# A change to a kernel

A Trainium2 kernel in raw Bass. Each change is traced through the code before it is run; then its result is given, and at the end why.

## The inputs

From the reference program:

~~~python
kernel_name = 'mk_decoder_preln_d1_seqx_r4_7512d7'
~~~

The reference program's inputs, by name, type and shape:

~~~text
x: float32 [1, 2048, 256]
ctx_1024: float32 [1, 1601, 256]
L0_attn_W1_q: float32 [64, 512]
L0_attn_W2_q: float32 [64, 512]
L0_attn_W1_k: float32 [64, 256]
L0_attn_W2_k: float32 [64, 256]
L0_attn_Wv: float32 [256, 256]
L0_attn_bv: float32 [256]
L0_attn_Wo: float32 [256, 256]
L0_attn_bo: float32 [256]
L0_xattn_Wq: float32 [256, 256]
L0_xattn_Wk: float32 [256, 256]
L0_xattn_Wv: float32 [256, 256]
L0_xattn_Wo: float32 [256, 256]
L0_xattn_bo: float32 [256]
L0_ffn_gate_query: float32 [16, 256]
L0_ffn_log_temp: float32 []
L0_ffn_w1: float32 [16, 256, 1024]
L0_ffn_b1: float32 [16, 1024]
L0_ffn_w2: float32 [16, 1024, 256]
L0_ffn_b2: float32 [16, 256]
~~~

## The kernel

This version passes the check below. Parts that the changes do not touch are left out, as marked.

~~~python
from contextlib import ExitStack
import concourse.bass as bass
import numpy as np
from concourse import mybir
F32 = mybir.dt.float32
BF16 = mybir.dt.bfloat16
U32 = mybir.dt.uint32
I32 = mybir.dt.int32
ALU = mybir.AluOpType
ACT = mybir.ActivationFunctionType
AX_X = mybir.AxisListType.X
P = 128
T = 2048
D = 256
DK = D // P
S = 1601
H = 16
DH = D // H
VW = DH + 1
VB = H * VW + (32 - VW)
VP = 288
NC = 6
TB = T // P
TILE = 512
NT = T // TILE
BPT = TILE // P
SB = -(-S // P)
SP = 1604
ST = -(-S // TILE)
E = 16
CAP = 64
FF = 1024
NSLOT = 8
NCH = P // E
CHUNK = T // NCH
NB1 = 5
NONES = 8
NG4 = 4 * NT
KEYS = [(0, 401), (401, 400), (801, 400), (1201, 400)]
EPS = 1e-5
SINK_ITERS = 6
LSCALE = 6.0 ** -0.5
BF16_ONES = float(np.array([0x3F803F80], np.uint32).view(np.float32)[0])
Q_PAIRS = [(0, 1), (0, 2), (0, 3), (1, 2), (1, 3), (2, 3)]
K_PAIRS = [(2, 3), (3, 1), (1, 2), (0, 3), (2, 0), (0, 1)]
Q_SLOTS = (0, 1, 0, 1, 2, 0)
K_SLOTS = (0, 0, 1, 1, 0, 2)
NS = len(Q_SLOTS)
W = dict(start=0.252, hungry=2.38, fed=0.0138, act_near=0.2601, max=2.2344, max_ahead=0.05, max_from=72.59,
         max_end=8.352, prep=0.7203, x=0.8092, lines=0.6125, ctx=1.4858, keys=0.045, early_ctx=0.2835,
         early_lines=9.408, early_x=5.6, ones=0.756, query=0.294, weights=0.003, late=1.5249)
def build_plan():
    quads, first = [], {}
    for kind in ("self", "cross"):
# ... lines 55 to 62 left out
    def load_x(kind, j):
        use = [(b, len(owner) + b - BPT * j) for b in range(BPT * j, BPT * j + BPT)]
        for b, u in use:
            owner.append((kind, b))
            loads_of[kind, b] = u
        return use
    def prep(j):
        use = load_x("prep", j)
        s = [("x_load", "prep", b, u) for b, u in use] + [("stats", "prep", b, u) for b, u in use] + [("carry", j)]
        for n, (b, u) in enumerate(use):
            s += [("norm", "prep", b, u)]
            if n >= 2:
                s += [("project", use[n - 2][0])]
            s += [("x_turn", "prep", b, u)]
        return s + [("project", use[-2][0]), ("project", use[-1][0]), ("carry_out", j)]
# ... lines 78 to 92 left out
    def query(j):
        use = load_x("query", j)
        s = [("x_load", "query", b, u) for b, u in use] + [("stats", "query", b, u) for b, u in use]
        for b, u in use:
            s += [("norm", "query", b, u), ("x_turn", "query", b, u)]
        return s + [("x_query", j, m) for m in range(DK)]
# ... lines 99 to 128 left out
    LAG, LAND, SWITCH = 0.15, 2.3, 0.11
# ... lines 130 to 133 left out
    def self_share(n):
        kind, j, g, i, _ = quads[n]
        return 1.0 - max(0, i - BPT * j) / BPT if kind == "self" else 1.0
    def work(step):
        kind = step[0]
# ... lines 139 to 199 left out
        if kind in ("carry", "carry_out"):
# ... lines 201 to 224 left out
        if kind in ("ctx_k", "x_query"):
# ... lines 226 to 270 left out
        if kind in ("qm_load", "qx_load"):
# ... lines 272 to 297 left out
    G_STEPS = ("ctx_k", "ctx_v", "x_turn", "project", "line_turn", "o_turn", "a_turn", "out_proj", "x_query", "max",
# ... lines 299 to 312 left out
        for engine, us, before, event, lag in work(step):
# ... lines 314 to 333 left out
    def weight(name, step):
        if name in ("scores", "pv"):
            return W["hungry"] if free["ACT"] - free["PE"] < W["act_near"] else W["fed"]
        if name == "max":
            want = (done["pv"] - W["max_from"]) / (n_quads - W["max_end"] - W["max_from"])
            return W["max"] if done["max"] < want * len(max_steps) else W["max_ahead"]
        early = ("lines_in", 1, 1) not in at
        if early and name in ("ctx", "lines", "x"):
            return W["early_" + name]
        if name == "x":
            return W["prep"] if ("lines_in", NT - 1, 1) not in at else W["x"]
        return W[name]
# ... lines 346 to 389 left out
    for s in plan:
        if s[0] in G_STEPS:
            assert s not in g_use
            g_use[s] = len(g_use)
    return plan, quads, g_use
def decoder_layer(nc, x, ctx_t, w_self, w_o, w_xq, w_xk, w_xv, w_xo, bv, bo, xbo, gate_t, log_temp, w1, b1, w2, b2, out):
    PLAN, QUADS, G_USE = build_plan()
    n_plan = len(PLAN)
    where = {s: n for n, s in enumerate(PLAN)}
    line_d = nc.dram_tensor("line_d", (2, 3, H * NC, T), BF16, kind="Internal").ap()
    xk_d = nc.dram_tensor("xk_d", (3, D, SP), BF16, kind="Internal").ap()
    xq_d = nc.dram_tensor("xq_d", (3, D, T), BF16, kind="Internal").ap()
    shift_d = nc.dram_tensor("shift_d", (NG4, 3, 4, TILE), BF16, kind="Internal").ap()
    x1_d = nc.dram_tensor("x1_d", (T, D), F32, kind="Internal").ap()
    xn_d = nc.dram_tensor("xn_d", (T, D), F32, kind="Internal").ap()
    affin_d = nc.dram_tensor("affin_d", (T, E), F32, kind="Internal").ap()
    ctx = ExitStack()
    with ctx:
        def sb(name, shape, dt=F32):
            return ctx.enter_context(nc.sbuf_tensor(name, shape, dt))
        def sem(name):
            return ctx.enter_context(nc.semaphore(name))
        self_region = sb("self_region", [P, 16896])
        k_line = self_region[:, 0:8192].bitcast(BF16).rearrange("p (a t) -> p a t", a=8)
        v_self = self_region[:, 8192:8192 + TB * VP].rearrange("p (b v) -> p b v", b=TB)
        q_line = [self_region[:, 12800 + 2048 * r:14848 + 2048 * r].bitcast(BF16).rearrange("p (a t) -> p a t", a=8)
                  for r in range(2)]
        cross_region = sb("cross_region", [P, H * SP // 2 + SB * VP])
        k_cross = cross_region[:, 0:H * SP // 2].bitcast(BF16).rearrange("p (h s) -> p h s", h=H)
        v_cross = cross_region[:, H * SP // 2:].rearrange("p (b v) -> p b v", b=SB)
        probs = sb("probs", [P, 4, 2, TILE])
# ... lines 421 to 428 left out
        even_region = sb("even_region", [P, 4096])
# ... lines 430 to 441 left out
        o_region = sb("o_region", [P, 4 * TILE])
# ... lines 443 to 453 left out
        late_region = sb("late_region", [P, 384])
# ... lines 455 to 478 left out
        ones = late_region[:, 0:P]
        tmp16 = late_region[:, P:P + 4 * E].rearrange("p (a e) -> p a e", a=4)
        temp = sb("temp", [P, 2])
        affin = logits
        affin_r = sink.rearrange("p b e -> p (b e)")
        chunk_v = o_region[:, 0:CHUNK]
        left_v = [chunk_v] + [even_region[:, CHUNK * r:CHUNK * (r + 1)] for r in range(CAP // 8 - 1)]
        best_v = o_region[:, CHUNK:CHUNK + CAP]
        best_i = o_region[:, CHUNK + CAP:CHUNK + 2 * CAP].bitcast(U32)
        best_f = o_region[:, CHUNK + 2 * CAP:CHUNK + 3 * CAP]
        cand_v = o_region[0:E, 512:512 + NCH // 2 * CAP]
        tops = o_region[0:E, 768:768 + CAP]
        best_t = o_region[0:CAP, 832:832 + P]
        over = o_region[:, 960:960 + 2 * CAP].rearrange("p (a n) -> p a n", a=2)
        shifted = [o_region[:, 1088 + 2 * CAP * r:1088 + 2 * CAP * (r + 1)] for r in range(2)]
        kept = o_region[:, 1344:1344 + CAP]
        limit = o_region[:, 1408:1416]
        counts = o_region[:, 1416:1418]
        sums = o_region[:, 1418:1422]
        need, taken, offset, left, n_here = (o_region[:, 1422 + r:1423 + r] for r in range(5))
        offset_i = o_region[:, 1428:1429].bitcast(I32)
        bit_i = o_region[:, 1430:1436].bitcast(I32)
        bits = o_region[:, 1436:1442]
        others = o_region[:, 1442:1448]
        bit_no = o_region[:, 1448:1454].bitcast(I32)
        same_expert = bo_sb[:, 0:P]
        chunks_before = bo_sb[:, P:2 * P]
        mirror = bv_sb[0:CAP, 168:168 + CAP]
        chunk_steps = late_region[:, P + 4 * E:P + 4 * E + NCH]
        chunk_base = late_region[:, P + 4 * E + NCH:P + 4 * E + NCH + 1]
        picked_affin = late_region[:, 256:256 + E // 2 * E].rearrange("p (i e) -> p i e", e=E)
        idx_gather = sb("idx_gather", [P, E // 2], U32)
        idx_scatter = sb("idx_scatter", [P, E // 2], U32)
        h_sb = [even_region[:, 0:1024], self_region[:, 0:1024]]
        h_t = [even_region[:, 1024:2048], self_region[:, 1024:2048]]
        b1_sb = [even_region[:, 2048:3072], even_region[:, 3072:4096], self_region[:, 3072:4096],
                 xb[:, :, :].rearrange("p r n -> p (r n)"), xn_t[:, :, :].rearrange("p k n -> p (k n)")[:, 0:FF]]
        x_e = [self_region[:, 2048 + D * r:2048 + D * (r + 1)] for r in range(2)]
        x_e += [w[:, k, :] for w in (wo_sb, wxq_sb, wxo_sb) for k in range(DK)]
        x_et = [self_region[:, 2560 + 256 * r:2816 + 256 * r].rearrange("p (k n) -> p k n", k=DK) for r in range(2)]
        y_e = x_e
        b2_places = [(parts_a[:, :, :].rearrange("p q t -> p (q t)").bitcast(F32), 0, 3), (wself_flat[:, 0:768], 3, 6),
                     (xn[:, :, :].rearrange("p r n -> p (r n)"), 6, 8)]
        b2_sb = [place[:, (i - first) * D:(i - first + 1) * D] for place, first, last in b2_places
                 for i in range(first, last)]
        row_no = bv_sb[:, 0:P]
# ... lines 525 to 529 left out
        mix = o_region[:, 1024:2048].rearrange("p (i n) -> p i n", i=E // 2)
        y_sum = [rest[:, D * r:D * (r + 1)] for r in range(2)]
        ps = [ctx.enter_context(nc.psum_tensor(f"scores{r}", [P, 2, TILE], F32)) for r in range(2)]
        po = ctx.enter_context(nc.psum_tensor("po", [P, TILE], F32))
        pg = [ctx.enter_context(nc.psum_tensor(f"g{r}", [P, TILE], F32)) for r in range(3)]
# ... lines 535 to 538 left out
        g_full = sem("g_full")
        g_free = sem("g_free")
        dve_step = sem("dve_step")
# ... lines 542 to 554 left out
        line_stored = [sem(f"line_stored{r}") for r in range(4)]
        lines_loaded = [sem(f"lines_loaded{j}") for j in range(NT)]
        parts_ready = sem("parts_ready")
        parts_stored = [sem(f"parts_stored{r}") for r in range(2)]
        keys_loaded = [sem(f"keys_loaded{g}") for g in range(4)]
        qm_loaded = [sem(f"qm_loaded{r}") for r in range(2)]
        qx_loaded = [sem(f"qx_loaded{r}") for r in range(2)]
        shift_split = sem("shift_split")
        shift_stored = sem("shift_stored")
        shift_loaded = [sem(f"shift_loaded{r}") for r in range(2)]
        temp_ready = sem("temp_ready")
        sink_ready = sem("sink_ready")
        sink_act = sem("sink_act")
        router_pe = sem("router_pe")
        picked = sem("picked")
        affin_stored = sem("affin_stored")
        gates_gathered = [sem(f"gates_gathered{i}") for i in range(E // 2)]
        gathered = [sem(f"gathered{i}") for i in range(E // 2)]
        b1_loaded = [sem(f"b1_loaded{r}") for r in range(NB1)]
        b2_loaded = sem("b2_loaded")
        h_turned = sem("h_turned")
        gelu_done = sem("gelu_done")
        same_ready = sem("same_ready")
        marked = sem("marked")
        pair_sums = sem("pair_sums")
        sums_read = sem("sums_read")
        placed = sem("placed")
        mixed = sem("mixed")
        merged = sem("merged")
        y_ready = sem("y_ready")
        scattered = sem("scattered")
        w1_loaded = [sem(f"w1_loaded{s}") for s in range(NSLOT)]
        w2_loaded = [sem(f"w2_loaded{s}") for s in range(NSLOT)]
        def g_at(step):
            return G_USE[step]
# ... lines 590 to 593 left out
        def count_before(test, step):
            return sum(1 for s in PLAN[:where[step]] if test(s))
# ... lines 596 to 607 left out
        for n, (kind, j, g, i, end) in enumerate(QUADS):
            last_quad[kind, j] = last_in[kind, j, g] = n
        evacs = [s for s in PLAN if s[0] == "o_evac"]
        x_stores = [sum(1 for s in joins if s[3] % 4 == r) for r in range(4)]
        evac_no = {(s[1], s[2], s[3]): n for n, s in enumerate(evacs)}
        def quad_cols(n):
            kind, j, g, i, _ = QUADS[n]
            off = max(0, i - BPT * j) * P if kind == "self" else 0
            rows = min(P, S - i * P) if kind == "cross" else P
            return off, rows
        ctx_splits = sum(1 for s in splits if s[0] == "ctx_k")
        ctx_parts = [-(-ctx_splits // 2), ctx_splits // 2]
        ctx_users = [g_at(s) for s in PLAN if s[0] in ("ctx_k", "ctx_v")]
        NG = len(G_USE)
        tail = ["col_turn", "col_back"] + [("col_sum", it) for it in range(SINK_ITERS)]
        tail += ["aff", "best_t", "cand_a", "cand_b", "limit", "sums", "tops", ("xe", 0), ("xe", 1), ("h", 0, 0), ("h", 0, 1), ("xe", 2),
                 ("h", 1, 0), ("h", 1, 1)]
        for i in range(E // 2):
            if i + 3 < E // 2:
                tail += [("xe", i + 3)]
            if i + 2 < E // 2:
                tail += [("h", i + 2, 0), ("h", i + 2, 1)]
            tail += [("y", i)]
        TG = {s: NG + n for n, s in enumerate(tail)}
        def tail_full(dve, name):
            dve.wait_ge(g_full, TG[name] + 1)
            return pg[TG[name] % 3]
        def tail_bank(pe, name):
            pe.wait_ge(g_free, TG[name] - 2)
            return pg[TG[name] % 3]
        def load_w1(eng, e):
            s = e % NSLOT
            eng.dma_start(slots[s][:, 0:2048].rearrange("p (k n) -> p k n", k=2),
                          w1[e].rearrange("(k p) n -> p k n", p=P)).then_inc(w1_loaded[s], 16)
        def load_w2(eng, e):
            s = e % NSLOT
            eng.dma_start(slots[s][:, 2048:4096].rearrange("p (k n) -> p k n", k=8),
                          w2[e].rearrange("(k p) n -> p k n", p=P)).then_inc(w2_loaded[s], 16)
        def load_line_side(eng, j, side):
            cols = slice(j * TILE, (j + 1) * TILE)
            slots_of, dst = ((Q_SLOTS, q_line[j % 2]), (K_SLOTS, k_line[:, :, cols]))[side]
            for s, part in enumerate(slots_of):
                src = line_d[side, part, :, cols].rearrange("(a e c) t -> c e a t", e=2, c=NC)
                for e in range(2):
                    eng.dma_start(dst[64 * e + s * NC:64 * e + (s + 1) * NC, :, :],
                                  src[:, e, :, :]).then_inc(lines_loaded[j], 16)
        block = ctx.enter_context(nc.Block())
        @block.sync
        def _(sp):
# ... lines 657 to 661 left out
            def plain_load(step):
# ... lines 663 to 671 left out
                if kind in ("query", "cross"):
                    us, cnt = stored[b]
                    sp.wait_ge(x_stored[us % 4], 16 * cnt)
                sp.dma_start(xb[:, r, :], src[b * P:(b + 1) * P, :]).then_inc(x_loaded[r], 16)
            for step in PLAN:
                kind = step[0]
# ... lines 678 to 684 left out
                elif kind == "stats" and step[3] == BPT:
                    for dst, src in ((wo_sb, w_o), (wxq_sb, w_xq), (wxo_sb, w_xo)):
                        sp.dma_start(dst[:, :, :], src.rearrange("(k p) n -> p k n", p=P)).then_inc(s_w["rest"], 16)
                    sp.dma_start(gate_sb[:, :, :], gate_t.rearrange("(k p) n -> p k n", p=P)).then_inc(s_w["rest"], 16)
                    for dst, src in ((bo_sb, bo), (xbo_sb, xbo)):
                        sp.dma_start(dst[:, :], src.partition_broadcast(P)).then_inc(s_w["rest"], 16)
                    sp.dma_start(temp[:, 0:1], log_temp.partition_broadcast(P)).then_inc(s_w["rest"], 16)
                elif kind in ("ctx_k", "x_query"):
# ... lines 693 to 700 left out
                    else:
                        _, j, m = step
                        dst = xq_d[:, m * P:(m + 1) * P, j * TILE:(j + 1) * TILE]
                        src = parts_q[r]
                    sp.dma_start(dst.rearrange("q p n -> p q n"), src).then_inc(parts_stored[r], 16)
                    n_parts[r] += 1
                elif kind == "keys_load":
# ... lines 708 to 710 left out
                    if gi:
                        sp.wait_ge(g_full, max(ctx_users) + 1)
                    if gi == 3:
                        for r in range(4):
# ... lines 715 to 720 left out
                elif kind in ("qm_load", "qx_load"):
# ... lines 722 to 725 left out
                    if k < 2:
                        sp.wait_ge(g_full, g_at(("line_turn", TB - 1)) + 1)
                    elif kind == "qm_load":
                        sp.wait_ge(g_full, g_at(("max", k - 2, BPT - 1, 3, ST - 1)) + 1)
                    else:
                        sp.wait_ge(scores_full, 2 * last_in["cross", (k - 2) // 4, (k - 2) % 4] + 2)
# ... lines 732 to 784 left out
            def load_b1(i):
                for e in range(2):
                    rows = slice(CAP * e, CAP * (e + 1))
                    sp.dma_start(b1_sb[i % NB1][rows, :], b1[2 * i + e].partition_broadcast(CAP)
                                 ).then_inc(b1_loaded[i % NB1], 16)
            for i in range(NB1):
                if b1_sb[i] is b1_sb[-1]:
                    sp.wait_ge(g_full, g_at(("gate", TB - 1)) + 1)
                load_b1(i)
            for r in range(2):
                sp.wait_ge(parts_stored[r], 16 * n_parts[r])
            by_parity = b2.rearrange("(i e) d -> e i d", e=2)
            for place, first, last in b2_places:
                for e in range(2):
                    rows = slice(CAP * e, CAP * (e + 1))
                    sp.dma_start(place[rows, :].rearrange("p (i n) -> p i n", n=D),
                                 by_parity[e][first:last, :].partition_broadcast(CAP)).then_inc(b2_loaded, 16)
            sp.wait_ge(router_pe, 3 + SINK_ITERS)
            sp.dma_start(affin_d.rearrange("(b p) e -> p b e", p=P), affin[:, :, :]).then_inc(affin_stored, 16)
            def next_w1(i):
                sp.wait_ge(g_free, TG["h", i, 1] + 1)
                if i + NB1 < E // 2:
                    load_b1(i + NB1)
                for e in range(2 * i + NSLOT, 2 * i + 2 + NSLOT):
                    load_w1(sp, e)
            later = (E - NSLOT) // 2
            next_w1(0)
            next_w1(1)
            for i in range(later):
                if i + 2 < later:
                    next_w1(i + 2)
                sp.wait_ge(g_free, TG["y", i] + 1)
                for e in range(2 * i + NSLOT, 2 * i + 2 + NSLOT):
                    load_w2(sp, e)
        @block.gpsimd
        def _(pool):
# ... lines 821 to 828 left out
            for step in PLAN:
# ... lines 830 to 835 left out
                elif kind == "bias":
# ... lines 837 to 840 left out
                    pool.tensor_tensor(xb[:, u % 4, :], xb[:, u % 4, :], (bo_sb if step[1] == "self" else xbo_sb)[:, :],
                                       ALU.add).then_inc(x_biased, 1)
                elif kind == "ones":
                    if step[1] == 3:
                        pool.wait_ge(g_full, max(ctx_users) + 1)
                        for r in range(2):
                            pool.wait_ge(parts_stored[r], 16 * ctx_parts[r])
# ... lines 848 to 872 left out
            pool.iota(row_no, pattern=[[1, P]], base=0, channel_multiplier=0,
                      allow_small_or_imprecise_dtypes=True).then_inc(const_ready, 1)
            pool.memset(first_half, 1.0).then_inc(const_ready, 1)
            pool.wait_ge(const_ready, 11)
            pool.affine_select(out=first_half, in_=first_half, compare_op=ALU.is_ge, fill=0.0, base=CAP - 1,
                               pattern=[[0, 1]], channel_multiplier=-1).then_inc(const_ready, 1)
            pool.wait_ge(const_ready, 12)
            pool.memset(mirror, 0.0).then_inc(const_ready, 1)
            pool.wait_ge(const_ready, 13)
            pool.affine_select(out=mirror, in_=mirror, compare_op=ALU.not_equal, fill=1.0, base=1 - CAP,
                               pattern=[[1, CAP]], channel_multiplier=1).then_inc(const_ready, 1)
            pool.wait_ge(const_ready, 14)
            pool.iota(bit_no, pattern=[[1, 6]], base=0, channel_multiplier=0).then_inc(const_ready, 1)
            pool.wait_ge(same_ready, 1)
            pool.affine_select(out=chunks_before, in_=same_expert, compare_op=ALU.is_gt, fill=0.0, base=0,
                               pattern=[[1, P]], channel_multiplier=-1).then_inc(const_ready, 1)
            pool.wait_ge(g_full, NG)
            pool.memset(attn[:, 0:P // 2], BF16_ONES).then_inc(const_ready, 1)
            pool.wait_ge(picked, 2)
            pool.wait_ge(affin_stored, 16)
            for r in range(2):
                pool.wait_ge(xn_stored[r], 16 * TB // 2)
            for r in range(4):
                pool.wait_ge(x_stored[r], 16 * x_stores[r])
            def gather_x(i):
                pool.indirect_dma_start(
                    x_e[i], None, xn_d, bass.IndirectOffsetOnAxis(idx_gather[:, i:i + 1], 0)).then_inc(gathered[i], 16)
            gather_x(0)
            gather_x(1)
            for i in range(E // 2):
                if i + 2 < E // 2:
                    gather_x(i + 2)
                pool.indirect_dma_start(
                    picked_affin[:, i, :], None, affin_d, bass.IndirectOffsetOnAxis(idx_gather[:, i:i + 1], 0)
                ).then_inc(gates_gathered[i], 16)
            pool.wait_ge(placed, 1)
            for i in range(E // 2):
                pool.wait_ge(y_ready, i + 1)
                if i:
                    pool.wait_ge(scattered, 16 * i)
                pool.indirect_dma_start(
                    out, bass.IndirectOffsetOnAxis(idx_scatter[:, i:i + 1], 0), y_e[i], None,
                    compute_op=ALU.add).then_inc(scattered, 16)
            pool.wait_ge(scattered, 16 * (E // 2))
        @block.scalar
        def _(act):
            act.wait_ge(s_w["rest"], 112)
            act.activation(temp[:, 1:2], temp[:, 0:1], ACT.Exp).then_inc(temp_ready, 1)
            for step in PLAN:
                if step[0] == "scores":
# ... lines 923 to 930 left out
                elif step[0] == "o_evac":
# ... lines 932 to 934 left out
                    if e >= 4:
                        users = [g_at(s) for s in PLAN if s[0] == "o_turn" and s[1] == evacs[e - 4][1]
                                 and s[2] // BPT == evacs[e - 4][2]]
                        act.wait_ge(g_full, max(users) + 1)
                    act.copy(o_sb[:, gi, :], po[:, :]).then_inc(o_free, 1)
                elif step == ("line_load", 0, 1):
# ... lines 941 to 948 left out
            act.wait_ge(sink_ready, 1)
            act.activation(affin[:, :, :], sink[:, :, :], ACT.Exp).then_inc(sink_act, 1)
            act.wait_ge(sink_ready, 2)
            act.activation(tmp16[:, 3, :], tmp16[:, 2, :], ACT.Ln).then_inc(sink_act, 1)
            act.wait_ge(g_free, TG["col_back"] + 1)
            act.activation(affin[:, :, :], sink[:, :, :], ACT.Exp).then_inc(sink_act, 1)
            def gelu(i):
                act.wait_ge(h_turned, i + 1)
                if i >= 2:
                    act.wait_ge(g_full, TG["y", i - 2] + 1)
                act.activation(h_t[i % 2], ps[i % 2][:, :, :].rearrange("p a b -> p (a b)"),
                               ACT.Gelu_apprx_tanh).then_inc(gelu_done, 1)
            def y_out(i):
                act.wait_ge(merged, i + 1)
                act.copy(y_e[i], po[:, 0:D]).then_inc(y_ready, 1)
# ... lines 964 to 971 left out
        def _(dve):
            steps = [0]
            def link(ins):
                steps[0] += 1
                ins.then_inc(dve_step, 1)
                dve.wait_ge(dve_step, steps[0])
            def full(step):
                dve.wait_ge(g_full, g_at(step) + 1)
                return pg[g_at(step) % 3]
            def rsqrt(y, v, t):
                yi, vi = y.bitcast(I32), v.bitcast(I32)
                link(dve.tensor_scalar(yi, vi, 1, None, ALU.logical_shift_right))
                link(dve.tensor_scalar(yi, yi, -1.0, float(0x5F3759DF), ALU.mult, ALU.add))
                for _ in range(3):
                    link(dve.tensor_tensor(t, y, y, ALU.mult))
                    link(dve.tensor_tensor(t, t, v, ALU.mult))
                    link(dve.tensor_scalar(t, t, -0.5, 1.5, ALU.mult, ALU.add))
                    link(dve.tensor_tensor(y, y, t, ALU.mult))
            def block_stats(u):
                r = u % 4
                if u >= 4 and loads[u - 4][1] != "self":
                    dve.wait_ge(xn_ready, norm_no[u - 4] + 1)
                link(dve.bn_stats(bn[:, r, :], xb[:, r, :]))
                link(dve.bn_aggr(mv[:, r, :], bn[:, r, :]))
                dve.tensor_scalar(mv[:, r, 1:2], mv[:, r, 1:2], EPS, None, ALU.add).then_inc(var_ready, 1)
            def split(src, parts, n, g_count):
                link(dve.tensor_copy(parts[:, 0, 0:n], src))
                dve.tensor_tensor(rest[:, 0:n], src, parts[:, 0, 0:n], ALU.subtract).then_inc(g_free, 1)
                dve.wait_ge(g_free, g_count)
                link(dve.tensor_copy(parts[:, 1, 0:n], rest[:, 0:n]))
                dve.tensor_tensor(parts[:, 2, 0:n], rest[:, 0:n], parts[:, 1, 0:n],
                                  ALU.subtract).then_inc(parts_ready, 1)
            def parts_free(step):
                n = splits.index(step)
                if n >= 2:
                    dve.wait_ge(parts_stored[n % 2], 16 * (n // 2))
                    dve.wait_ge(parts_ready, n)
                return n % 2
# ... lines 1010 to 1167 left out
            def col_view(ap):
                return ap.rearrange("p b e -> p e b")
            def over_experts(v):
                return v.unsqueeze(2).broadcast_to((P, TB, E))
            def over_blocks(v):
                return v.unsqueeze(1).broadcast_to((P, TB, E))
# ... lines 1174 to 1188 left out
            link(dve.tensor_tensor(sink[:, :, :], sink[:, :, :], over_experts(tmp16[:, 3, :]), ALU.subtract))
            dve.reduce_max(col, col_view(sink[:, :, :]), AX_X).then_inc(router_pe, 1)
            g = tail_full(dve, "col_turn")
            dve.reduce_max(turned[:, 1, 0:1], g[0:E, 0:P], AX_X).then_inc(g_free, 1)
            dve.wait_ge(g_free, TG["col_turn"] + 1)
            dve.tensor_scalar(turned[:, 0, :], ones[0:E, :], turned[:, 1, 0:1], None, ALU.mult).then_inc(router_pe, 1)
            g = tail_full(dve, "col_back")
            dve.tensor_tensor(sink[:, :, :], sink[:, :, :], over_blocks(g[:, 0:E]), ALU.subtract).then_inc(g_free, 1)
            dve.wait_ge(sink_act, 3)
            for it in range(SINK_ITERS):
                if it:
                    link(dve.reduce_sum(row, affin[:, :, :], AX_X))
                    link(dve.reciprocal(row, row))
                    link(dve.tensor_tensor(affin[:, :, :], affin[:, :, :], over_experts(row), ALU.mult))
                dve.reduce_sum(col, col_view(affin[:, :, :]), AX_X).then_inc(router_pe, 1)
                g = tail_full(dve, ("col_sum", it))
                dve.reciprocal(col, g[:, 0:E]).then_inc(g_free, 1)
                dve.wait_ge(g_free, TG["col_sum", it] + 1)
                last = dve.tensor_tensor(affin[:, :, :], affin[:, :, :], over_blocks(col), ALU.mult)
                if it < SINK_ITERS - 1:
                    link(last)
                else:
                    last.then_inc(router_pe, 1)
            dve.wait_ge(router_pe, 3 + SINK_ITERS)
            dve.tensor_copy(affin_r.rearrange("p (f c e) -> p c f e", f=2, e=E),
                            affin.rearrange("p (c f) e -> p c f e", f=2)).then_inc(router_pe, 1)
            dve.wait_ge(const_ready, 9)
            link(dve.reduce_sum(chunk_base, chunk_steps, AX_X))
            g = tail_full(dve, "aff")
            dve.tensor_copy(chunk_v, g[:, 0:CHUNK]).then_inc(g_free, 1)
            dve.wait_ge(g_free, TG["aff"] + 1)
            eights = [slice(8 * r, 8 * r + 8) for r in range(CAP // 8)]
            for r, eight in enumerate(eights):
# ... lines 1222 to 1225 left out
                else:
                    dve.max(best_v[:, eight], left_v[r]).then_inc(router_pe, 1)
            dve.wait_ge(router_pe, 5 + SINK_ITERS)
            def find_places(first, last):
                for r in range(first, last):
                    link(dve.max_index(best_i[:, eights[r]], best_v[:, eights[r]], left_v[r]))
# ... lines 1232 to 1235 left out
            dve.tensor_copy(cand_v, g[0:E, 0:NCH // 2 * CAP]).then_inc(g_free, 1)
            dve.wait_ge(g_free, TG["cand_a"] + 1)
            find_places(2, 3)
            g = tail_full(dve, "cand_b")
            dve.tensor_tensor(cand_v, g[0:E, 0:NCH // 2 * CAP], cand_v, ALU.max).then_inc(g_free, 1)
            dve.wait_ge(g_free, TG["cand_b"] + 1)
            for r in range(CAP // 8):
                vals = tops[:, 8 * r:8 * r + 8]
# ... lines 1244 to 1246 left out
                else:
                    dve.max(vals, cand_v).then_inc(router_pe, 1)
            find_places(3, 5)
            g = tail_full(dve, "limit")
            dve.tensor_copy(limit, g[:, 0:8]).then_inc(g_free, 1)
            dve.wait_ge(g_free, TG["limit"] + 1)
            link(dve.tensor_scalar(over[:, 0, :], best_v, limit[:, 7:8], None, ALU.is_gt))
            link(dve.tensor_scalar(over[:, 1, :], best_v, limit[:, 7:8], None, ALU.is_ge))
            dve.reduce_sum(counts, over, AX_X).then_inc(router_pe, 1)
            for r in range(2):
                link(dve.memset(shifted[r][:, 0:CAP], 0.0))
            find_places(5, 8)
            link(dve.tensor_scalar(best_f, best_i, chunk_base, None, ALU.add))
            g = tail_full(dve, "sums")
            dve.tensor_copy(sums, g[:, 0:4]).then_inc(g_free, 1)
            dve.wait_ge(g_free, TG["sums"] + 1)
            link(dve.tensor_scalar(need, sums[:, 0:1], -1.0, float(CAP), ALU.mult, ALU.add))
            link(dve.scalar_tensor_tensor(out=taken, in0=sums[:, 3:4], scalar=sums[:, 2:3], in1=need,
                                          op0=ALU.subtract, op1=ALU.min))
            link(dve.tensor_tensor(offset, sums[:, 2:3], taken, ALU.add))
            link(dve.tensor_tensor(left, need, taken, ALU.subtract))
            link(dve.scalar_tensor_tensor(out=n_here, in0=left, scalar=counts[:, 0:1], in1=counts[:, 1:2],
                                          op0=ALU.add, op1=ALU.min))
            link(dve.scalar_tensor_tensor(out=shifted[0][:, CAP:2 * CAP], in0=row_no[:, 0:CAP], scalar=n_here,
                                          in1=best_f, op0=ALU.is_lt, op1=ALU.mult))
            link(dve.tensor_copy(offset_i, offset))
            link(dve.tensor_tensor(bit_i, offset_i.broadcast_to((P, 6)), bit_no, ALU.logical_shift_right))
            link(dve.tensor_scalar(bit_i, bit_i, 1, None, ALU.bitwise_and))
            link(dve.tensor_copy(bits, bit_i))
            link(dve.tensor_scalar(others, bits, -1.0, 1.0, ALU.mult, ALU.add))
            for k in range(6):
                src, dst = shifted[k % 2], shifted[1 - k % 2]
                link(dve.tensor_scalar(kept, src[:, CAP:2 * CAP], others[:, k:k + 1], None, ALU.mult))
                last = dve.scalar_tensor_tensor(out=dst[:, CAP:2 * CAP], in0=src[:, CAP - (1 << k):2 * CAP - (1 << k)],
                                                scalar=bits[:, k:k + 1], in1=kept, op0=ALU.mult, op1=ALU.add)
                if k < 5:
                    link(last)
                else:
                    last.then_inc(router_pe, 1)
            g = tail_full(dve, "tops")
            by_pair = g[0:CAP, 0:E].rearrange("p (i e) -> p e i", e=2)
            for e in range(2):
                dve.tensor_copy(idx_gather[CAP * e:CAP * (e + 1), :], by_pair[:, e, :]).then_inc(picked, 1)
            link(dve.tensor_copy(idx_f[0:CAP, :], by_pair[:, 0, :]))
            dve.tensor_copy(idx_f[CAP:P, :], by_pair[:, 1, :]).then_inc(g_free, 1)
            dve.wait_ge(g_free, TG["tops"] + 1)
            dve.wait_ge(const_ready, 15)
            def mark_tokens():
                dve.tensor_tensor(marks, row_no.unsqueeze(1).broadcast_to((P, E // 2, P)),
                                  idx_f.unsqueeze(2).broadcast_to((P, E // 2, P)), ALU.is_equal).then_inc(marked, 1)
            def read_sums():
                dve.wait_ge(pair_sums, 2)
                link(dve.tensor_tensor(mix[:, :, 0:CAP], ps[0][:, 0, :].rearrange("p (i n) -> p i n", n=CAP),
                                       idx_f.unsqueeze(2).broadcast_to((P, E // 2, CAP)), ALU.is_equal))
                counts_of = ps[1][:, :, :].rearrange("p a b -> p (a b)").rearrange("p (i n) -> p i n", n=P)
                dve.scalar_tensor_tensor(out=unused, in0=counts_of, scalar=0.0,
                                         in1=row_no.unsqueeze(1).broadcast_to((P, E // 2, P)), op0=ALU.is_equal,
                                         op1=ALU.mult).then_inc(sums_read, 1)
            def place_rows():
                dve.wait_ge(sums_read, 1)
                link(dve.reduce_sum(again, mix[:, :, 0:CAP], AX_X))
                link(dve.reduce_max(spare, unused, AX_X))
                link(dve.tensor_scalar(again, again, first_half, None, ALU.subtract))
                link(dve.tensor_scalar(keep, again, -1.0, 1.0, ALU.mult, ALU.add))
                link(dve.tensor_tensor(mix[:, :, CAP:P], ident[:, CAP:P].unsqueeze(1).broadcast_to((P, E // 2, CAP)),
                                       keep.unsqueeze(2).broadcast_to((P, E // 2, CAP)), ALU.mult))
                link(dve.tensor_tensor(spare, spare, idx_f, ALU.subtract))
                link(dve.tensor_tensor(spare, spare, again, ALU.mult))
                dve.tensor_tensor(idx_scatter[:, :], idx_f, spare, ALU.add).then_inc(placed, 1)
            def expert_in(i):
                g = tail_full(dve, ("xe", i))
                dve.tensor_copy(x_et[i % 2], g[:, 0:DK * P].rearrange("p (k n) -> p k n", k=DK)).then_inc(g_free, 1)
            def hidden(i):
                dve.wait_ge(b1_loaded[i % NB1], 32 * (i // NB1 + 1))
                if i >= 2:
                    dve.wait_ge(h_turned, i - 1)
                for f in range(2):
                    g = tail_full(dve, ("h", i, f))
                    dve.tensor_tensor(h_sb[i % 2][:, f * TILE:(f + 1) * TILE], g[:, :],
                                      b1_sb[i % NB1][:, f * TILE:(f + 1) * TILE], ALU.add).then_inc(g_free, 1)
            def expert_out(i):
                dve.wait_ge(gates_gathered[i], 16)
                for e in range(2):
                    rows = slice(CAP * e, CAP * (e + 1))
                    last = dve.tensor_scalar(mix[rows, i, :], mix[rows, i, :],
                                             picked_affin[rows, i, 2 * i + e:2 * i + e + 1], None, ALU.mult)
                last.then_inc(mixed, 1)
                g = tail_full(dve, ("y", i))
                if i == 0:
                    dve.wait_ge(b2_loaded, 96)
                if i >= 2:
                    dve.wait_ge(merged, i - 1)
                dve.tensor_tensor(y_sum[i % 2], g[:, 0:D], b2_sb[i], ALU.add).then_inc(g_free, 1)
            mark_tokens()
            expert_in(0)
            expert_in(1)
            read_sums()
            hidden(0)
            expert_in(2)
            hidden(1)
            place_rows()
            for i in range(E // 2):
                if i + 3 < E // 2:
                    expert_in(i + 3)
                if i + 2 < E // 2:
                    hidden(i + 2)
                expert_out(i)
        @block.tensor
        def _(pe):
            def bank(step):
                n = g_at(step)
                if n >= 3:
                    pe.wait_ge(g_free, n - 2)
                return pg[n % 3]
            def after(step):
                pe.wait_ge(g_free, g_at(step) + 1)
# ... lines 1363 to 1411 left out
            def keep_busy(n, bank=ps[0][:, 0, 0:D]):
                for _ in range(n):
                    pe.matmul(bank, ident[:, :], xbo_sb[:, :], start=True, stop=True)
# ... lines 1415 to 1538 left out
            for c in range(0, NCH, 2):
                mm = pe.matmul(g[0:E, c // 2 * CAP:(c // 2 + 1) * CAP], ident[:, c * E:(c + 1) * E], best_v,
                               start=True, stop=True)
            mm.then_inc(g_full, 1)
            g = tail_bank(pe, "cand_b")
            pe.wait_ge(const_ready, 14)
            pe.wait_ge(g_free, TG["best_t"] + 1)
            for c in range(1, NCH, 2):
                mm = pe.matmul(g[0:E, c // 2 * CAP:(c // 2 + 1) * CAP], best_t[:, c * E:(c + 1) * E], mirror,
                               start=True, stop=True)
            mm.then_inc(g_full, 1)
            keep_busy(15)
            g = tail_bank(pe, "limit")
            pe.wait_ge(same_ready, 1)
            pe.wait_ge(router_pe, 6 + SINK_ITERS)
            pe.matmul(g[:, 0:8], same_expert[0:E, :], tops[:, CAP - 8:CAP], start=True, stop=True).then_inc(g_full, 1)
            keep_busy(2)
            g = tail_bank(pe, "sums")
            pe.wait_ge(const_ready, 16)
            pe.wait_ge(router_pe, 7 + SINK_ITERS)
            pe.matmul(g[:, 0:2], same_expert, counts, start=True, stop=True)
            pe.matmul(g[:, 2:4], chunks_before, counts, start=True, stop=True).then_inc(g_full, 1)
            keep_busy(17)
            g = tail_bank(pe, "tops")
            pe.wait_ge(router_pe, 8 + SINK_ITERS)
            pe.matmul(g[0:CAP, 0:E], shifted[0][:, CAP:2 * CAP], same_expert[:, 0:E], start=True, stop=True).then_inc(g_full, 1)
            pe.wait_ge(exp_done, 2 * len(QUADS))
            for i in range(E // 2):
# ... lines 1567 to 1569 left out
            def expert_in(i):
                g = tail_bank(pe, ("xe", i))
                pe.wait_ge(gathered[i], 16)
                for k in range(DK):
                    mm = pe.transpose(g[:, k * P:(k + 1) * P], x_e[i][:, k * P:(k + 1) * P], ident[:, :])
                mm.then_inc(g_full, 1)
            def hidden(i):
                for e in range(2):
                    n = 2 * i + e
                    pe.wait_ge(w1_loaded[n % NSLOT], 16 * (n // NSLOT + 1))
                pe.wait_ge(g_free, TG["xe", i] + 1)
                for f in range(2):
                    g = tail_bank(pe, ("h", i, f))
                    for k in range(DK):
                        for e in range(2):
                            w = slots[(2 * i + e) % NSLOT][:, 0:2048].rearrange("p (k n) -> p k n", k=DK)
                            mm = pe.matmul(g[CAP * e:CAP * (e + 1), :], x_et[i % 2][:, k, CAP * e:CAP * (e + 1)],
                                           w[:, k, f * TILE:(f + 1) * TILE], start=(k == 0), stop=(k == DK - 1))
                    mm.then_inc(g_full, 1)
            def turn_hidden(i):
                pe.wait_ge(g_free, TG["h", i, 1] + 1)
                if i >= 2:
                    pe.wait_ge(gelu_done, i - 1)
                else:
                    pe.wait_ge(sums_read, 1)
                pt = ps[i % 2][:, :, :].rearrange("p a b -> p (a b)")
                for f in range(8):
                    mm = pe.transpose(pt[:, f * P:(f + 1) * P], h_sb[i % 2][:, f * P:(f + 1) * P], ident[:, :])
                mm.then_inc(h_turned, 1)
            def expert_out(i):
                g = tail_bank(pe, ("y", i))
                pe.wait_ge(gelu_done, i + 1)
                for n in range(2 * i, 2 * i + 2):
                    pe.wait_ge(w2_loaded[n % NSLOT], 16 * (n // NSLOT + 1))
                for f in range(8):
                    for e in range(2):
                        w = slots[(2 * i + e) % NSLOT][:, 2048:4096].rearrange("p (k n) -> p k n", k=8)
                        mm = pe.matmul(g[CAP * e:CAP * (e + 1), 0:D],
                                       h_t[i % 2][:, f * P + CAP * e:f * P + CAP * (e + 1)], w[:, f, :],
                                       start=(f == 0), stop=(f == 7))
                mm.then_inc(g_full, 1)
            def count_marks():
                pe.wait_ge(const_ready, 17)
                pe.wait_ge(marked, 1)
                for half_of in range(2):
                    mm = pe.matmul(ps[1][:, half_of, :], ones_b, marks[:, 4 * half_of:4 * half_of + 4, :],
                                   start=True, stop=True)
                mm.then_inc(pair_sums, 1)
            def merge(i):
                pe.wait_ge(mixed, i + 1)
                pe.wait_ge(g_free, TG["y", i] + 1)
                if i == 0:
                    pe.wait_ge(placed, 1)
                    pe.wait_ge(o_free, len(evacs))
                else:
                    pe.wait_ge(y_ready, i)
                pe.matmul(po[:, 0:D], mix[:, i, :], y_sum[i % 2], start=True, stop=True).then_inc(merged, 1)
            pe.wait_ge(o_free, len(evacs))
            keep_busy(1, po[:, 0:D])
            count_marks()
            keep_busy(2, po[:, 0:D])
            expert_in(0)
            expert_in(1)
            hidden(0)
            expert_in(2)
            hidden(1)
            turn_hidden(0)
            for i in range(E // 2):
                if i + 1 < E // 2:
                    turn_hidden(i + 1)
                if i:
                    merge(i - 1)
                if i + 3 < E // 2:
                    expert_in(i + 3)
                if i + 2 < E // 2:
                    hidden(i + 2)
                expert_out(i)
            merge(E // 2 - 1)
def kernel(**inputs):
    import numpy as np
    import concourse.bacc as bacc
    from concourse.bass_utils import run_bass_kernel_spmd
    def turned(name):
        return np.ascontiguousarray(np.asarray(inputs[name]).T)
    def array(name):
        return np.ascontiguousarray(np.asarray(inputs[name]))
# ... lines 1656 to 1677 left out
    args = [nc.dram_tensor(f"in_{n}", a.shape, mybir.dt.from_np(a.dtype), kind="ExternalInput").ap()
            for n, a in layout.items()]
    out = nc.dram_tensor("out", (T, D), F32, kind="ExternalOutput").ap()
# ... lines 1681 to 1684 left out
~~~

## The check

Each version is built for the chip and then run in the instruction-level simulator with its race detector on. The run must end, and the outputs must be finite and agree with the reference within bounds. A version can fail by a data race, a semaphore race, a deadlock, NaN or inf, wrong values, a read of memory that it has not written, or a refusal by the build. The simulator fills memory that was never written with NaN and refuses most reads of bytes that still belong to an earlier tile.

## Change 1, to the kernel above

~~~diff
--- before.py
+++ after.py
@@ -402,7 +402,6 @@
     shift_d = nc.dram_tensor("shift_d", (NG4, 3, 4, TILE), BF16, kind="Internal").ap()
     x1_d = nc.dram_tensor("x1_d", (T, D), F32, kind="Internal").ap()
     xn_d = nc.dram_tensor("xn_d", (T, D), F32, kind="Internal").ap()
-    affin_d = nc.dram_tensor("affin_d", (T, E), F32, kind="Internal").ap()
     ctx = ExitStack()
     with ctx:
         def sb(name, shape, dt=F32):
@@ -506,7 +505,8 @@
         mirror = bv_sb[0:CAP, 168:168 + CAP]
         chunk_steps = late_region[:, P + 4 * E:P + 4 * E + NCH]
         chunk_base = late_region[:, P + 4 * E + NCH:P + 4 * E + NCH + 1]
-        picked_affin = late_region[:, 256:256 + E // 2 * E].rearrange("p (i e) -> p i e", e=E)
+        gates = late_region[:, 256:256 + E // 2]
+        shifted_v = [even_region[:, 2 * CAP * r:2 * CAP * (r + 1)] for r in range(2)]
         idx_gather = sb("idx_gather", [P, E // 2], U32)
         idx_scatter = sb("idx_scatter", [P, E // 2], U32)
         h_sb = [even_region[:, 0:1024], self_region[:, 0:1024]]
@@ -567,8 +567,7 @@
         sink_act = sem("sink_act")
         router_pe = sem("router_pe")
         picked = sem("picked")
-        affin_stored = sem("affin_stored")
-        gates_gathered = [sem(f"gates_gathered{i}") for i in range(E // 2)]
+        values_ready = sem("values_ready")
         gathered = [sem(f"gathered{i}") for i in range(E // 2)]
         b1_loaded = [sem(f"b1_loaded{r}") for r in range(NB1)]
         b2_loaded = sem("b2_loaded")
@@ -621,7 +620,7 @@
         NG = len(G_USE)
         tail = ["col_turn", "col_back"] + [("col_sum", it) for it in range(SINK_ITERS)]
         tail += ["aff", "best_t", "cand_a", "cand_b", "limit", "sums", "tops", ("xe", 0), ("xe", 1), ("h", 0, 0), ("h", 0, 1), ("xe", 2),
-                 ("h", 1, 0), ("h", 1, 1)]
+                 ("h", 1, 0), ("h", 1, 1), "gates"]
         for i in range(E // 2):
             if i + 3 < E // 2:
                 tail += [("xe", i + 3)]
@@ -799,8 +798,6 @@
                     rows = slice(CAP * e, CAP * (e + 1))
                     sp.dma_start(place[rows, :].rearrange("p (i n) -> p i n", n=D),
                                  by_parity[e][first:last, :].partition_broadcast(CAP)).then_inc(b2_loaded, 16)
-            sp.wait_ge(router_pe, 3 + SINK_ITERS)
-            sp.dma_start(affin_d.rearrange("(b p) e -> p b e", p=P), affin[:, :, :]).then_inc(affin_stored, 16)
             def next_w1(i):
                 sp.wait_ge(g_free, TG["h", i, 1] + 1)
                 if i + NB1 < E // 2:
@@ -889,7 +886,6 @@
             pool.wait_ge(g_full, NG)
             pool.memset(attn[:, 0:P // 2], BF16_ONES).then_inc(const_ready, 1)
             pool.wait_ge(picked, 2)
-            pool.wait_ge(affin_stored, 16)
             for r in range(2):
                 pool.wait_ge(xn_stored[r], 16 * TB // 2)
             for r in range(4):
@@ -902,9 +898,6 @@
             for i in range(E // 2):
                 if i + 2 < E // 2:
                     gather_x(i + 2)
-                pool.indirect_dma_start(
-                    picked_affin[:, i, :], None, affin_d, bass.IndirectOffsetOnAxis(idx_gather[:, i:i + 1], 0)
-                ).then_inc(gates_gathered[i], 16)
             pool.wait_ge(placed, 1)
             for i in range(E // 2):
                 pool.wait_ge(y_ready, i + 1)
@@ -1269,16 +1262,19 @@
                                           op0=ALU.add, op1=ALU.min))
             link(dve.scalar_tensor_tensor(out=shifted[0][:, CAP:2 * CAP], in0=row_no[:, 0:CAP], scalar=n_here,
                                           in1=best_f, op0=ALU.is_lt, op1=ALU.mult))
+            def move(bufs, k):
+                src, dst = bufs[k % 2], bufs[1 - k % 2]
+                link(dve.tensor_scalar(kept, src[:, CAP:2 * CAP], others[:, k:k + 1], None, ALU.mult))
+                return dve.scalar_tensor_tensor(out=dst[:, CAP:2 * CAP],
+                                                in0=src[:, CAP - (1 << k):2 * CAP - (1 << k)],
+                                                scalar=bits[:, k:k + 1], in1=kept, op0=ALU.mult, op1=ALU.add)
             link(dve.tensor_copy(offset_i, offset))
             link(dve.tensor_tensor(bit_i, offset_i.broadcast_to((P, 6)), bit_no, ALU.logical_shift_right))
             link(dve.tensor_scalar(bit_i, bit_i, 1, None, ALU.bitwise_and))
             link(dve.tensor_copy(bits, bit_i))
             link(dve.tensor_scalar(others, bits, -1.0, 1.0, ALU.mult, ALU.add))
             for k in range(6):
-                src, dst = shifted[k % 2], shifted[1 - k % 2]
-                link(dve.tensor_scalar(kept, src[:, CAP:2 * CAP], others[:, k:k + 1], None, ALU.mult))
-                last = dve.scalar_tensor_tensor(out=dst[:, CAP:2 * CAP], in0=src[:, CAP - (1 << k):2 * CAP - (1 << k)],
-                                                scalar=bits[:, k:k + 1], in1=kept, op0=ALU.mult, op1=ALU.add)
+                last = move(shifted, k)
                 if k < 5:
                     link(last)
                 else:
@@ -1325,12 +1321,7 @@
                     dve.tensor_tensor(h_sb[i % 2][:, f * TILE:(f + 1) * TILE], g[:, :],
                                       b1_sb[i % NB1][:, f * TILE:(f + 1) * TILE], ALU.add).then_inc(g_free, 1)
             def expert_out(i):
-                dve.wait_ge(gates_gathered[i], 16)
-                for e in range(2):
-                    rows = slice(CAP * e, CAP * (e + 1))
-                    last = dve.tensor_scalar(mix[rows, i, :], mix[rows, i, :],
-                                             picked_affin[rows, i, 2 * i + e:2 * i + e + 1], None, ALU.mult)
-                last.then_inc(mixed, 1)
+                dve.tensor_scalar(mix[:, i, :], mix[:, i, :], gates[:, i:i + 1], None, ALU.mult).then_inc(mixed, 1)
                 g = tail_full(dve, ("y", i))
                 if i == 0:
                     dve.wait_ge(b2_loaded, 96)
@@ -1338,12 +1329,30 @@
                     dve.wait_ge(merged, i - 1)
                 dve.tensor_tensor(y_sum[i % 2], g[:, 0:D], b2_sb[i], ALU.add).then_inc(g_free, 1)
             mark_tokens()
+            for r in range(2):
+                link(dve.memset(shifted_v[r][:, 0:CAP], 0.0))
+            link(dve.scalar_tensor_tensor(out=shifted_v[0][:, CAP:2 * CAP], in0=row_no[:, 0:CAP], scalar=n_here,
+                                          in1=best_v, op0=ALU.is_lt, op1=ALU.mult))
+            link(move(shifted_v, 0))
+            link(move(shifted_v, 1))
             expert_in(0)
             expert_in(1)
+            link(move(shifted_v, 2))
             read_sums()
             hidden(0)
             expert_in(2)
+            for k in range(3, 5):
+                link(move(shifted_v, k))
+            move(shifted_v, 5).then_inc(values_ready, 1)
             hidden(1)
+            g = tail_full(dve, "gates")
+            for e in range(2):
+                last = dve.tensor_copy(gates[CAP * e:CAP * (e + 1), :],
+                                       g[0:CAP, 0:E].rearrange("p (i e) -> p e i", e=2)[:, e, :])
+                if e == 0:
+                    link(last)
+            last.then_inc(g_free, 1)
+            dve.wait_ge(g_free, TG["gates"] + 1)
             place_rows()
             for i in range(E // 2):
                 if i + 3 < E // 2:
@@ -1633,6 +1642,9 @@
             hidden(0)
             expert_in(2)
             hidden(1)
+            g = tail_bank(pe, "gates")
+            pe.wait_ge(values_ready, 1)
+            pe.matmul(g[0:CAP, 0:E], shifted_v[0][:, CAP:2 * CAP], same_expert[:, 0:E], start=True, stop=True).then_inc(g_full, 1)
             turn_hidden(0)
             for i in range(E // 2):
                 if i + 1 < E // 2:
~~~

### Trace

1. The hunks, in order.
 - `affin_d` (DRAM) goes.
 - `picked_affin` goes. `gates` = `late_region[:, 256:264]` and `shifted_v[r]` = `even_region[:, 128r:128r+128]` come.
 - Semaphores `affin_stored` and `gates_gathered` go; `values_ready` comes.
 - `tail` gains `"gates"` after `("h", 1, 1)`, so later `TG` values and `pg` banks shift by one.
 - SP loses the `affin_d` store and its wait on `router_pe`.
 - Pool loses a wait on `affin_stored` and eight indirect gathers.
 - The six-trip shift loop becomes `move(bufs, k)`, using `kept`, `others`, `bits`.
 - `expert_out` scales `mix[:, i, :]` once, with `gates[:, i:i+1]`.
 - The DVE tail gains memsets, an initial masked `best_v`, moves 0 and 1 before `expert_in(0)`, move 2 before `read_sums()`, moves 3 to 5 after `hidden(0)` and `expert_in(2)`, and a copy of `gates`.
 - PE gains one matmul into the `"gates"` bank.

2. Removed names. Every use of `affin_d`, `affin_stored`, `gates_gathered` and `picked_affin` in the printed lines is deleted by the diff. The SP wait on `router_pe` guarded only the deleted store; `next_w1` has its own wait on `g_free`. Pool still waits on `picked` before the row gathers. This closes.

3. Ring of `pg` banks. From index n of `("xe", 0)`: xe0 n, xe1 n+1, h00 n+2, h01 n+3, xe2 n+4, h10 n+5, h11 n+6, gates n+7. PE issues in that order, and DVE drains in that order: `expert_in(0)`, `expert_in(1)`, `hidden(0)`, `expert_in(2)`, `hidden(1)`, gates. `tail_bank(pe, "gates")` waits `g_free` ≥ n+5, which is xe2 freed, in the same bank (difference 3). The two gate copies increment `g_free` once. Order and counts agree.

4. Does PE waiting on `values_ready` deadlock? DVE reaches `move(shifted_v, 5)` after `expert_in(2)`, which needs xe2 from PE, issued before the wait. `read_sums` needs `pair_sums`, from `count_marks`, earlier still. DVE's `hidden(1)` needs PE's `hidden(1)`, which precedes the gates matmul. No cycle appears.

5. Legality of the matmul. `shifted_v[0][:, 64:128]` is 128 partitions by 64 columns and the moving operand is `same_expert[:, 0:E]`, 128 by 16. The output is `g[0:64, 0:16]`, with the shape of the `"tops"` matmul. The gate copies read PSUM partitions 0 to 63 and write partitions 0 to 63 and 64 to 127 on VectorE. No illegal operand is seen.

6. Space for `shifted_v` on arrival. `CHUNK` = 2048 / 8 = 256, so `left_v[1]` to `left_v[7]` fill `even_region[:, 0:1792]`. Their last DVE reads are in the `find_places` calls, each under `link`, before the memsets. `b1_sb[0]` and `b1_sb[1]` begin at columns 2048 and 3072. The initial state is therefore free to be written. `n_here` (column 1426) and `best_v` (256 to 319) still hold their values, since `read_sums` has not yet run. Moves 0, 1 and 2 are linked.

7. What happens to the tables in `o_region` during `read_sums()`? `mix` is `o_region[:, 1024:2048]` as eight groups of 128. `read_sums` writes `mix[:, :, 0:CAP]`; for i = 3 that is columns 1408 to 1471. `bits` is 1436 to 1441 and `others` is 1442 to 1447. Both lie inside. `kept`, 1344 to 1407, is the upper half of group 2 and is not written here. After `read_sums`, `others[:, 3:6]` and `bits[:, 3:6]` are results of `ALU.is_equal` against `idx_f`, not bits of the offset. The write is under `link`, so it is ordered before the later moves; it is a fault of value, with nothing unordered in it. Shifts by 8, 16 and 32 would use wrong selectors.

8. What happens to `shifted_v` itself during `hidden(0)`? `h_sb[0]` is `even_region[:, 0:1024]`. The f = 0 trip writes columns 0 to 511 by
 `dve.tensor_tensor(h_sb[i % 2][:, f * TILE:(f + 1) * TILE], g[:, :], ...).then_inc(g_free, 1)`.
 `shifted_v[0]` is columns 0 to 127 and `shifted_v[1]` is 128 to 255, so both are wholly covered. Move 2 left its result in `bufs[1]`; the carried values are gone. The first instruction of move 3 is
 `dve.tensor_scalar(kept, src[:, CAP:2 * CAP], others[:, k:k + 1], ...)` with src = `shifted_v[1]`, thus it reads columns 192 to 255, just written by h00.

9. Is that read ordered after the h00 write? The h00 write signals only `g_free`, to n+3. DVE then issues h01 and xe2, with waits on `g_full` alone. For h01, PE's `tail_bank` waits `g_free` ≥ n+1. For xe2 it waits `g_free` ≥ n+2, which says xe1 is drained, not h00. PE's `hidden(0)` also waits only for `TG["xe", 0] + 1`. Then `gathered[2]` comes from Pool, which waits for nothing from `hidden`. So no chain of waits carries h00's completion back to DVE before move 3. No `link` or `dve.wait_ge(g_free, ...)` stands between either. The latest `dve_step` wait is in `read_sums`, before `hidden(0)`.

10. Does DVE's own order suffice? The Trainium skill (VectorE page) says the flush after each op does not make a same-engine read-after-write safe. It reports that an intervening op removed staleness on silicon, which is a measurement rather than a semaphore edge. The kernel's discipline agrees: DVE waits on its own increments at each such dependence, for example `dve.wait_ge(g_free, TG["aff"] + 1)` after `chunk_v` and `dve.wait_ge(sums_read, 1)` in `place_rows`. Here h00's write and move 3's read overlap with no semaphore edge. Two accesses to the same SBUF bytes are unordered, one of them a write.

11. Does PE race with the moves? PE's `turn_hidden(0)` reads `h_sb[0]`, which moves 3 to 5 also overwrite at columns 64 to 127 and 192 to 255. PE first waits on `values_ready` in the same queue, which move 5 raises after linked predecessors, so that pair is ordered. The transposed hidden rows of experts 0 and 1 would nevertheless carry move data in place of activations.

12. `gates` at `late_region[:, 256:264]`: the first copy is linked, and the second is waited for through `g_free` before `place_rows()`. `expert_out` reads after that. `mix[:, i, :]` is completed by linked writes. This place is orderly; only its content is bad.

13. Weighing. Steps 7, 8 and 11 make the outputs wrong on every schedule, found when the result is compared at the end. Step 9 is met earlier, during the run, at the first read of move 3: it collides with the bytes of h00 with no wait between, in fixed program order, so it does not depend on timing. The forecast is a data race between `hidden(0)` and `move(shifted_v, 3)` over `even_region`; wrong values are the alternative if same-engine order counts as enough.

Verdict before the run: it fails with a data race (chance of passing: 2 in 100).

### Result

The version failed with a data race.

~~~text
RaceCondition: Single-core race (core 0)
READ(even_region) without proper synchronization with prior op WRITE(even_region) which is DVE instruction #1979, but this READ is only synchronized with DVE instructions through #1977.
Prior Instruction I-7988 : DVE TensorTensor wait:S[g_full]>=1273 out=[dt.float32@even_region_set:[[4096, 128], [1, 512]]] in=[dt.float32@g0_set:[[512, 128], [1, 512]], dt.float32@even_region_set+2048:[[4096, 128], [1, 512]]] op=AluOpType.add  update:S[g_free]++1
Current Instruction I-7993 : DVE TensorScalarPtr out=[dt.float32@o_region_set+1344:[[2048, 128], [1, 64]]] in=[dt.float32@even_region_set+192:[[4096, 128], [1, 64]], dt.float32@o_region_set+1445:[[2048, 128], [1, 1]]] op0=AluOpType.mult reverse0=False op1=AluOpType.bypass reverse1=False apply_transpose=False is_tensor_scalar_addr=False is_scalar_tensor_tensor=False is_tensor_tensor_scan=False negate_second_output=False  update:S[dve_step]++1
~~~

## Trying a fix

Steps 8 and 9 found it: write #1979, I-7988, is the first half of `hidden(0)`; read I-7993 is move 3, synchronized through #1977. Step 7's selectors fall too. All moves must precede `read_sums()`, and the gates matmul must finish before `hidden(0)` overwrites `shifted_v`.

~~~diff
--- before.py
+++ after.py
@@ -620,6 +620,6 @@
         NG = len(G_USE)
         tail = ["col_turn", "col_back"] + [("col_sum", it) for it in range(SINK_ITERS)]
-        tail += ["aff", "best_t", "cand_a", "cand_b", "limit", "sums", "tops", ("xe", 0), ("xe", 1), ("h", 0, 0), ("h", 0, 1), ("xe", 2),
-                 ("h", 1, 0), ("h", 1, 1), "gates"]
+        tail += ["aff", "best_t", "cand_a", "cand_b", "limit", "sums", "tops", ("xe", 0), ("xe", 1), "gates",
+                 ("h", 0, 0), ("h", 0, 1), ("xe", 2), ("h", 1, 0), ("h", 1, 1)]
         for i in range(E // 2):
             if i + 3 < E // 2:
@@ -1338,12 +1338,7 @@
             expert_in(0)
             expert_in(1)
-            link(move(shifted_v, 2))
-            read_sums()
-            hidden(0)
-            expert_in(2)
-            for k in range(3, 5):
+            for k in range(2, 5):
                 link(move(shifted_v, k))
             move(shifted_v, 5).then_inc(values_ready, 1)
-            hidden(1)
             g = tail_full(dve, "gates")
             for e in range(2):
@@ -1354,4 +1349,8 @@
             last.then_inc(g_free, 1)
             dve.wait_ge(g_free, TG["gates"] + 1)
+            read_sums()
+            hidden(0)
+            expert_in(2)
+            hidden(1)
             place_rows()
             for i in range(E // 2):
@@ -1640,10 +1639,10 @@
             expert_in(0)
             expert_in(1)
+            g = tail_bank(pe, "gates")
+            pe.wait_ge(values_ready, 1)
+            pe.matmul(g[0:CAP, 0:E], shifted_v[0][:, CAP:2 * CAP], same_expert[:, 0:E], start=True, stop=True).then_inc(g_full, 1)
             hidden(0)
             expert_in(2)
             hidden(1)
-            g = tail_bank(pe, "gates")
-            pe.wait_ge(values_ready, 1)
-            pe.matmul(g[0:CAP, 0:E], shifted_v[0][:, CAP:2 * CAP], same_expert[:, 0:E], start=True, stop=True).then_inc(g_full, 1)
             turn_hidden(0)
             for i in range(E // 2):
~~~

Move 5 signals `values_ready`, PE's gates matmul signals `g_full`, and DVE waits for it before `read_sums()` and `hidden(0)`, so neither can overwrite live selectors or shifted values. PE, DVE and `tail` agree on xe0, xe1, gates, h00; one increment is kept on each side. No space is added. The remaining risk is a value or space fault that the race hid, perhaps in left-out aliases, but the moved work still uses the same places. Chance of passing: 90 in 100.

The patched version passed the check.

The run confirms the patched version against the check; it was not run on a chip. It cures both overwrites and keeps the gates on the core. It gives up the interleaving: moves 3 to 5 no longer fall after `hidden(0)`, and PE's `hidden(0)` now queues behind `values_ready`. "All moves must precede `read_sums()`" is too strong: selectors held outside `o_region` would also survive. No run tested one reorder alone.

## Why change 1 failed

The rule that decides the case comes from the message: a wait or an explicit drain must cover an earlier op on the same engine before its bytes are read. Before the change `even_region` carried no shift data into `hidden(0)`, and the last use of `bits` and `others` came before `read_sums()`.

A chip would be harmed (not run): by the code, the hidden values overwrite the half-shifted ones even with perfect ordering. The skill page on VectorE reports that one intervening op removed staleness, so the ordering gap alone may be harmless there.

The trace in hindsight. The forecast was right. Steps 8 and 9 decided it.

Step 9 has one false phrase: "PE's `hidden(0)` also waits only for `TG["xe", 0] + 1`". It also waits on `w1_loaded` and, in `tail_bank`, on `g_free`. None of these carries the completion of the first half back to DVE, so the finding stands.

Step 6 calls the space free without the places of `marks` and `unused`, which are left out.

The result settles step 10's doubt: same-engine order did not count for the check. The second fault, step 7, is absent from the patched version, where the last move reads `bits` before `read_sums()` writes `mix`. Its effect on outputs was not run by itself.

To carry over. When a multi-step computation is spread between other stages of one engine, check for every scratch buffer it carries which stages in between write those columns under another name. Such a write loses the carried values even where a wait orders it before the next read; where no wait does, the check can report it as a data race first.
